# A change to a kernel

A Trainium2 kernel in raw Bass. Each change is traced through the code before it is run; then its result is given, and at the end why.

## The inputs

From the reference program:

~~~python
kernel_name = 'mk_seq_preln_d2_jaxref_r8_34ec51'
~~~

The reference program's inputs, by name, type and shape:

~~~text
L0_attn_x: float32 [4, 1024, 128]
L0_attn_norm_w: float32 [128]
L0_attn_in_proj_w: float32 [512, 128]
L0_attn_conv_w: float32 [256, 4]
L0_attn_conv_b: float32 [256]
L0_attn_x_proj_w: float32 [40, 256]
L0_attn_dt_proj_w: float32 [256, 8]
L0_attn_dt_proj_b: float32 [256]
L0_attn_A_log: float32 [256, 16]
L0_attn_D: float32 [256]
L0_attn_out_proj_w: float32 [128, 256]
L0_ffn_gate_w: float32 [128, 16]
L0_ffn_gate_b: float32 [16]
L0_ffn_ew1: float32 [16, 128, 256]
L0_ffn_ew3: float32 [16, 128, 256]
L0_ffn_ew2: float32 [16, 256, 128]
L0_ffn_sw1: float32 [2, 128, 256]
L0_ffn_sw3: float32 [2, 128, 256]
L0_ffn_sw2: float32 [2, 256, 128]
L1_attn_WQ: float32 [16, 8, 128]
L1_attn_WK: float32 [16, 8, 128]
L1_attn_WV: float32 [16, 8, 128]
L1_attn_WO: float32 [16, 128, 8]
L1_ffn_Wg: float32 [128, 8]
L1_ffn_bg: float32 [8]
L1_ffn_Wt: float32 [128, 1]
L1_ffn_bt: float32 [1]
L1_ffn_W1: float32 [8, 128, 512]
L1_ffn_b1: float32 [8, 512]
L1_ffn_W2: float32 [8, 512, 128]
L1_ffn_b2: float32 [8, 128]
~~~

## The kernel

This version passes the check below. Parts that the changes do not touch are left out, as marked.

~~~python
from contextlib import ExitStack
import concourse.bass as bass
from concourse import mybir
F32 = mybir.dt.float32
BF16 = mybir.dt.bfloat16
ALU = mybir.AluOpType
ACT = mybir.ActivationFunctionType
AX = mybir.AxisListType
P = 128
D = 128
BATCH, SEQ = 4, 1024
TOK = BATCH * SEQ
CH = 512
NCH = TOK // CH
CPB = SEQ // CH
NT = TOK // P
# ... lines 17 to 19 left out
STATE = 16
# ... lines 21 to 33 left out
    def sb(self, name, shape, dt=F32):
        return self.stack.enter_context(self.nc.sbuf_tensor(f"{self.name}_{name}", shape, dt))
    def ps(self, name, shape, dt=F32):
        return self.stack.enter_context(self.nc.psum_tensor(f"{self.name}_{name}", shape, dt))
    def sem(self, name):
        self.sems.append(self.nc.alloc_semaphore(f"{self.name}_{name}"))
        return self.sems[-1]
    def block(self):
        return self.nc.Block()
def waited(eng, passed):
    eng.sem_inc(passed, 1)
# ... lines 45 to 83 left out
        s_w = ph.sem("weights_loaded")
        s_x = [ph.sem(f"x_loaded{i}") for i in range(NCH)]
# ... lines 86 to 108 left out
        s_exp = ph.sem("exp_done")
# ... lines 110 to 114 left out
        s_st = [ph.sem(f"stored{i}") for i in range(2)]
# ... lines 116 to 310 left out
        ident = ph.sb("ident", [P, P])
# ... lines 312 to 326 left out
        p_o = ph.ps("p_o", [P, SEQ])
        s_w = ph.sem("weights_loaded")
        s_a = ph.sem("a_ready")
        s_c = [ph.sem(f"c_loaded{i}") for i in range(STATE)]
# ... lines 331 to 339 left out
        s_o = ph.sem("out_proj_done")
        s_x = ph.sem("residual_added")
        hold = ph.sem("wait_passed")
# ... lines 343 to 436 left out
            def _(pool):
                with pool.Fori(0, BATCH) as b:
                    for i in range(NIT):
                        blk, s = i // STATE, i % STATE
                        pool.wait_ge(s_scan, b * NIT + i + 1)
                        pool.wait_ge(s_c[s], b * 16 + 16)
                        pool.wait_ge(s_acc, b * NIT + max(i - 1, 0))
                        pool.tensor_tensor(hc[:, i % 2], h[:, i % 2], c_bc[:, s], ALU.mult).then_inc(s_hc, 1)
# ... lines 445 to 460 left out
        s_w = ph.sem("ones_loaded")
# ... lines 462 to 469 left out
        hold = ph.sem("wait_passed")
        with ph.block() as block:
            @block.sync
            def _(sp):
                sp.dma_start(ones[:], w["ones_over_d"]).then_inc(s_w, 16)
# ... lines 475 to 501 left out
            def _(dve):
                dve.memset(eps[:], EPS).then_inc(s_eps, 1)
                with dve.Fori(0, BATCH) as b:
                    seq = bass.ds(b * SEQ, SEQ)
                    dve.wait_ge(s_mean, b + 1)
                    dve.tensor_tensor(lnT[:, seq], xT[:, seq], p_mean[:], ALU.subtract).then_inc(s_xc, 1)
                    dve.wait_ge(s_rstd, b + 1)
                    dve.tensor_tensor(lnT[:, seq], lnT[:, seq], rstd[:], ALU.mult).then_inc(s_xn, 1)
def router0(nc, lnT, rows, weight, put, get, w, scratch):
    E, T = EXP0, NT
    U32 = mybir.dt.uint32
    with Phase(nc, "router") as ph:
# ... lines 514 to 516 left out
        before = ph.sb("before", [P, P], BF16)
# ... lines 518 to 530 left out
        add = ph.sb("add", [P, E], U32)
# ... lines 532 to 549 left out
        ident = ph.sb("ident", [P, P])
# ... lines 551 to 553 left out
        s_w = ph.sem("weights_loaded")
# ... lines 555 to 558 left out
        s_exp = ph.sem("exp_done")
# ... lines 560 to 600 left out
            def _(act):
                act.wait_ge(s_v, 3)
                act.activation(tmp[:], score[:], ACT.Exp).then_inc(s_exp, 1)
                for c in range(NCH):
                    act.wait_ge(s_turn, c + 1)
                    act.activation(rows[:, c * (CH // P):(c + 1) * (CH // P)], p_x[:, c % 2], ACT.Copy).then_inc(s_row, 1)
# ... lines 607 to 692 left out
def experts0(nc, xT, lnT, rows, weight, put, get, w, scratch):
    M = HID0 // P
# ... lines 695 to 699 left out
    with Phase(nc, "experts") as ph:
        ident = ph.sb("ident", [P, P])
# ... lines 702 to 713 left out
        p_t = ph.ps("p_t", [P, 2, CH // P, D])
# ... lines 715 to 717 left out
        s_w = [ph.sem(f"weights_loaded{i}") for i in range(2)]
        s_t = ph.sem("slots_turned")
        s_xs = ph.sem("turned_copied")
        s_up = ph.sem("up_done")
        s_silu = ph.sem("silu_done")
        s_g = ph.sem("gated_ready")
# ... lines 724 to 735 left out
        s_x = ph.sem("residual_added")
        last = EXP0 // 2 - 1
        def started(i, units):
            return not isinstance(i, int) or i * 4 >= units
        with ph.block() as block:
            @block.sync
            def _(sp):
                sp.dma_start(ws[:], w["ew"][EXP0:SLOTS0].rearrange("s p n -> p s n")).then_inc(s_id, 16)
                sp.dma_start(ident[:], w["ident"]).then_inc(s_id, 16)
                def load(e, s):
                    slots = scratch["slots"][0:NSLOT].rearrange("(e q p) d -> e p q d", p=P, e=EXP0)
                    sp.dma_start(xr[:, s], slots[bass.ds(e, 1)].rearrange("o p q d -> (o p) q d")).then_inc(s_xr[s], 16)
                    sp.dma_start(wts[:, s], w["ew"][bass.ds(e, 1)].rearrange("o p n -> p (o n)")).then_inc(s_w[s], 16)
                def store(e, c):
                    sp.wait_ge(s_yr, e * 2 + c + 1)
                    rows_of = scratch["y"][0:NSLOT].rearrange("(e q p) d -> e p q d", p=P, e=EXP0)
                    sp.dma_start(rows_of[bass.ds(e, 1), :, FIRST[c]:FIRST[c] + TILES[c]].rearrange("o p q d -> (o p) q d"),
                                 yr[:, c, 0:TILES[c]]).then_inc(s_yst[c], 16)
# ... lines 754 to 766 left out
            def _(pe):
# ... lines 768 to 784 left out
                def turn(i, v):
                    s, c = v // 2, v % 2
                    if c == 0:
                        pe.wait_ge(s_xr[s], i * 16 + 16)
                    if started(i, 2 - v):
                        pe.wait_ge(s_xs, i * 4 + v - 1)
                    for q in range(TILES[c]):
                        mm = pe.transpose(p_t[:, c, q], xr[:, s, FIRST[c] + q], ident[:])
                    mm.then_inc(s_t, 1)
# ... lines 794 to 815 left out
                def pair(i, first=False, final=False):
# ... lines 817 to 853 left out
            def _(act):
# ... lines 855 to 869 left out
                def pair(i, first=False):
# ... lines 871 to 890 left out
            def _(dve):
# ... lines 892 to 897 left out
                def shared_add(c):
                    dve.wait_ge(s_sy, c + 1)
                    xt = xT[:, c * CH:(c + 1) * CH]
# ... lines 901 to 917 left out
                def pair(i, final=False):
# ... lines 919 to 938 left out
                def residual(c):
                    dve.wait_ge(s_turn, c + 1)
                    dve.wait_ge(s_sx, NCH)
                    xt = xT[:, c * CH:(c + 1) * CH]
# ... lines 943 to 953 left out
            def _(pool):
                for t in range(NT):
                    for k in range(TOPK):
                        pool.indirect_dma_start(scratch["slots"], bass.IndirectOffsetOnAxis(ap=put[:, k, t:t + 1], axis=0),
                                                rows[:, t], None).then_inc(s_put, 16)
                for c in range(2):
                    pool.wait_ge(s_yst[c], 16 * EXP0)
                for t in range(NT):
                    for k in range(TOPK):
                        pool.indirect_dma_start(mine[:, k, t], None, scratch["y"],
                                                bass.IndirectOffsetOnAxis(ap=get[:, k, t:t + 1], axis=0)).then_inc(s_get[t // (CH // P)], 16)
HEADS, DH = 16, 8
GH = 4
GROUPS = HEADS // GH
UNITS = BATCH * GROUPS
KT = SEQ // P
VW = DH + 1
PARTS = 3
PAIRS = PARTS * PARTS
MROW = 96
SCALE = DH ** -0.5
MASKED = -1e30
def qkv(nc, lnT, w, scratch):
    with Phase(nc, "qkv") as ph:
# ... lines 978 to 984 left out
        s_w = ph.sem("weights_loaded")
# ... lines 986 to 989 left out
        s_mid = ph.sem("mid_cut")
# ... lines 991 to 993 left out
        s_st = [ph.sem(f"parts_stored{i}") for i in range(2)]
        s_vst = [ph.sem(f"v_stored{i}") for i in range(2)]
        with ph.block() as block:
            @block.sync
            def _(sp):
                sp.dma_start(wqk[:], w["wqk"]).then_inc(s_w, 16)
                sp.dma_start(wv[:], w["wv"]).then_inc(s_w, 16)
                with sp.Fori(0, BATCH) as b:
                    for c in range(CPB):
                        for j in range(2):
                            sp.wait_ge(s_cut, b * 4 + 2 * c + j + 1)
                            for a in range(PARTS + 2 * j):
                                sp.dma_start(scratch["parts"][j, bass.ds(b, 1), :, a, :, c * CH:(c + 1) * CH]
                                             .rearrange("o h r t -> (o h) r t"),
                                             parts[:, j, a % PARTS]).then_inc(s_st[j], 16)
                        sp.wait_ge(s_vc, b * 2 + c + 1)
                        sp.dma_start(scratch["v"][bass.ds(b, 1), :, :, c * (KT // CPB):(c + 1) * (KT // CPB)]
                                     .rearrange("o g p k n -> p (o g) k n"),
                                     vp[:, c].rearrange("p g k h v -> p g k (h v)")).then_inc(s_vst[c], 16)
                for j in range(2):
                    sp.wait_ge(s_st[j], 16 * (PARTS + 2 * j) * NCH)
                    sp.wait_ge(s_vst[j], 16 * BATCH)
            @block.tensor
            def _(pe):
                pe.wait_ge(s_w, 32)
                for g in range(NCH):
                    for j in range(2):
                        pe.wait_ge(s_rest, 2 * max(g - 1, 0) + j + 1 if g else 0)
                        pe.matmul(p_qk[:, j], wqk[:, j], lnT[:, g * CH:(g + 1) * CH], start=True, stop=True).then_inc(s_qk, 1)
                    pe.wait_ge(s_vc, g)
                    for t in range(CH // P):
                        mm = pe.matmul(p_v[:, t], lnT[:, g * CH + t * P:g * CH + (t + 1) * P], wv[:], start=True, stop=True)
                    mm.then_inc(s_v, 1)
            @block.scalar
            def _(act):
                act.wait_ge(s_one, 1)
                with act.Fori(0, BATCH) as b:
                    for c in range(CPB):
                        act.wait_ge(s_v, b * 2 + c + 1)
                        act.wait_ge(s_vst[c], b * 16)
                        for t in range(CH // P):
                            ins = act.activation(vp[:, c, :, t, :, 0:DH],
                                                 p_v[:, t].rearrange("p (g h v) -> p g h v", g=GROUPS, h=GH), ACT.Copy)
                        ins.then_inc(s_vc, 1)
            @block.vector
            def _(dve):
                dve.memset(vp[:], 1.0).then_inc(s_one, 1)
                with dve.Fori(0, NCH) as g:
                    for j in range(2):
                        n = g * 2 + j
                        dve.wait_ge(s_qk, n + 1)
                        dve.wait_ge(s_st[j], g * (16 * (PARTS + 2 * j)))
                        dve.tensor_copy(parts[:, j, 0], p_qk[:, j]).then_inc(s_hi, 1)
                        dve.wait_ge(s_hi, n + 1)
                        dve.wait_ge(s_cut, n)
                        dve.tensor_tensor(rest[:], p_qk[:, j], parts[:, j, 0], ALU.subtract).then_inc(s_rest, 1)
                        dve.wait_ge(s_rest, n + 1)
# ... lines 1051 to 1077 stand in the diff
        s_qset = ph.sem("query_stacks_zeroed")
        s_kset = ph.sem("key_stacks_set")
        s_mx0 = ph.sem("maxima_filled")
# ... lines 1081 to 1240 stand in the diff
                    dve.memset(qs[s][:].bitcast(mybir.dt.uint32), 0).then_inc(s_qset, 1)
# ... lines 1242 to 1269 stand in the diff
                    pool.memset(ks[s][:].bitcast(mybir.dt.uint32), 0).then_inc(s_kz, 1)
                pool.wait_ge(s_kz, 2)
# ... lines 1272 to 1347 stand in the diff
    E, T = EXP1, NT
    with Phase(nc, "router1") as ph:
        ident = ph.sb("ident", [P, P])
        gate_w = ph.sb("gate_w", [P, E + 1])
        gate_b = ph.sb("gate_b", [P, E + 1])
        b2 = ph.sb("b2", [E, D])
        logit = ph.sb("logit", [P, T, E + 1])
        top = ph.sb("top", [P, T])
# ... lines 1356 to 1361 left out
        p_lg = ph.ps("p_lg", [P, T, E + 1])
        p_t = ph.ps("p_t", [E, 2, CH])
        p_b = ph.ps("p_b", [P, 2, CH])
        s_w = ph.sem("weights_loaded")
# ... lines 1366 to 1369 left out
        s_t = ph.sem("turned")
        s_tc = ph.sem("turned_copied")
        s_b = ph.sem("bias_product")
        s_x = ph.sem("residual_added")
        with ph.block() as block:
            @block.sync
            def _(sp):
                for dst, src in ((ident, w["ident"]), (gate_w, w["gate1_w"]), (gate_b, w["gate1_b"]), (b2, w["b2"])):
                    sp.dma_start(dst[:], src).then_inc(s_w, 16)
            @block.tensor
            def _(pe):
                pe.wait_ge(s_w, 64)
# ... lines 1382 to 1385 left out
                for c in range(NCH):
                    if c >= 2:
                        pe.wait_ge(s_tc, c - 1)
                        pe.wait_ge(s_x, c - 1)
                    for t in range(CH // P):
                        mm = pe.transpose(p_t[:, c % 2, t * P:(t + 1) * P], tmp[:, c * (CH // P) + t], ident[:])
                    mm.then_inc(s_t, 1)
# ... lines 1393 to 1395 left out
            def _(act):
                act.wait_ge(s_v, 3)
                act.activation(tmp[:], score[:], ACT.Exp).then_inc(s_e, 1)
                act.activation(sig[:], logit[:, :, E], ACT.Exp, scale=-1.0).then_inc(s_e, 1)
            @block.vector
            def _(dve):
# ... lines 1402 to 1407 left out
                dve.wait_ge(s_w, 64)
# ... lines 1409 to 1427 left out
                for c in range(NCH):
                    dve.wait_ge(s_t, c + 1)
                    dve.tensor_copy(wt[:, c * CH:(c + 1) * CH], p_t[:, c % 2]).then_inc(s_tc, 1)
                    dve.wait_ge(s_b, c + 1)
                    xt = xT[:, c * CH:(c + 1) * CH]
                    dve.tensor_tensor(xt, xt, p_b[:, c % 2], ALU.add).then_inc(s_x, 1)
def experts1(nc, xT, lnT, wtok, w):
    F = HID1 // P
    NU = 2 * NCH
    with Phase(nc, "experts1") as ph:
        ident = ph.sb("ident", [P, P])
# ... lines 1439 to 1445 left out
        s_w = ph.sem("weights_loaded")
        s_zero = ph.sem("acc_zeroed")
        s_up = ph.sem("up_done")
        s_g = ph.sem("gelu_done")
        s_y = ph.sem("down_done")
        s_acc = ph.sem("accumulated")
        s_t = ph.sem("turned")
        s_x = ph.sem("residual_added")
        hold = ph.sem("wait_passed")
        with ph.block() as block:
            @block.sync
            def _(sp):
                sp.dma_start(ident[:], w["ident"]).then_inc(s_id, 16)
                sp.dma_start(b1[:], w["b1"]).then_inc(s_id, 16)
                with sp.Fori(0, EXP1 // 2) as i:
                    for s in range(2):
                        sp.wait_ge(s_y, i * NU)
                        sp.dma_start(wts[:, s], w["fw"][bass.ds(i * 2 + s, 1)].rearrange("o p n -> p (o n)")).then_inc(s_w, 16)
# ... lines 1464 to 1529 left out
        for part in range(3):
# ... lines 1531 to 1545 left out
def lay_out(inputs):
# ... lines 1547 to 1558 left out
    for part in range(3):
# ... lines 1560 to 1576 left out
    hk = HEADS * DH
    out["wqk"] = np.stack([i["L1_attn_WQ"].reshape(hk, D).T, i["L1_attn_WK"].reshape(hk, D).T], axis=1)
    out["wv"] = c(i["L1_attn_WV"].reshape(hk, D).T)
    out["wo"] = c(i["L1_attn_WO"].transpose(0, 2, 1).reshape(hk, D))
# ... lines 1581 to 1587 left out
def program(nc, w, scratch, yT, stages=("mamba", "moe0", "attn", "moe1"), x_in=None):
    with Phase(nc, "main") as main:
        xT = main.sb("xT", [P, TOK])
        if x_in is not None:
            with Phase(nc, "load") as ph:
                s_x = ph.sem("x_loaded")
                with ph.block() as block:
                    @block.sync
                    def _(sp):
                        sp.dma_start(xT[:], x_in).then_inc(s_x, 16)
                        sp.wait_ge(s_x, 16)
        if "mamba" in stages:
            with Phase(nc, "mamba") as ph:
                delta = ph.sb("delta", [P, BATCH, NBLK, SEQ])
                du = ph.sb("du", [P, BATCH, NBLK, SEQ])
                bc_split = ph.sb("bc_split", [P, TOK], BF16)
                mamba_prep(nc, xT, delta, du, bc_split, w["x"], w, scratch)
                mamba_scan(nc, xT, delta, du, bc_split, w, scratch)
        if "moe0" in stages:
            with Phase(nc, "moe0") as ph:
                lnT = ph.sb("lnT", [P, TOK])
                rows = ph.sb("rows", [P, NT, D])
# ... lines 1610 to 1612 left out
                layer_norm(nc, xT, lnT, w, "norm1")
                router0(nc, lnT, rows, weight, put, get, w, scratch)
                experts0(nc, xT, lnT, rows, weight, put, get, w, scratch)
        if "attn" in stages:
            with Phase(nc, "qkv_of") as ph:
# ... lines 1618 to 1625 stand in the diff
                wtok = ph.sb("wtok", [P, EXP1, NT])
                layer_norm(nc, xT, lnT, w, "norm3")
                router1(nc, xT, lnT, wtok, w)
                experts1(nc, xT, lnT, wtok, w)
        with Phase(nc, "store") as ph:
            s_y = ph.sem("y_stored")
            with ph.block() as block:
                @block.sync
                def _(sp):
                    sp.dma_start(yT, xT[:]).then_inc(s_y, 16)
                    sp.wait_ge(s_y, 16)
SCRATCH = {
# ... lines 1638 to 1644 stand in the diff
    import concourse.bacc as bacc
    from concourse.bass_utils import run_bass_kernel_spmd
    nc = bacc.Bacc("TRN2", target_bir_lowering=False, num_devices=1)
    arrays = {f"{k}_dram": v for k, v in {**lay_out(inputs), **shape_constants()}.items()}
    w = {k[:-5]: nc.dram_tensor(k, v.shape, mybir.dt.from_np(v.dtype), kind="ExternalInput").ap() for k, v in arrays.items()}
    scratch = {k: nc.dram_tensor(f"{k}_scratch", s, dt, kind="Internal").ap() for k, (s, dt) in SCRATCH.items()}
    yT = nc.dram_tensor("y_dram", (P, TOK), F32, kind="ExternalOutput").ap()
    program(nc, w, scratch, yT)
    got = run_bass_kernel_spmd(nc, [arrays], core_ids=[0]).results[0]["y_dram"]
    return np.ascontiguousarray(got.T).reshape(BATCH, SEQ, D)
~~~

## The check

Each version is built for the chip and then run in the instruction-level simulator with its race detector on. The run must end, and the outputs must be finite and agree with the reference within bounds. A version can fail by a data race, a semaphore race, a deadlock, NaN or inf, wrong values, a read of memory that it has not written, or a refusal by the build. The simulator fills memory that was never written with NaN and refuses most reads of bytes that still belong to an earlier tile.

## Change 1, to the kernel above

~~~diff
--- before.py
+++ after.py
@@ -1051,27 +1051,30 @@
                         dve.tensor_copy(parts[:, j, 1], rest[:]).then_inc(s_mid, 1)
                         dve.wait_ge(s_mid, n + 1)
                         dve.tensor_tensor(parts[:, j, 2], rest[:], parts[:, j, 1], ALU.subtract).then_inc(s_cut, 1)
-def attention(nc, w, scratch):
-    NMAX = GH * (KT + KT // 2)
-    NST = KT + KT // 2
-    LOADS = 16 * (3 + 3 + 1)
+def attention(nc, att, w, scratch):
+    HALF = KT // 2
+    NST = KT + HALF
+    NEXP = 2 * NST
+    LOADS = 16 * (PARTS * (CPB + 1) + 1)
+    LAST = UNITS - 1
     with Phase(nc, "attn") as ph:
+        ident = ph.sb("ident", [P, P])
         identb = ph.sb("identb", [P, P], BF16)
         mask_q = ph.sb("mask_q", [P, P], BF16)
         mask_k = ph.sb("mask_k", [P, P], BF16)
-        qs = [ph.sb(f"qs{i}", [P, GH, SEQ], BF16) for i in range(2)]
+        qs = [ph.sb(f"qs{i}", [P, CPB, GH, CH], BF16) for i in range(2)]
         ks = [ph.sb(f"ks{i}", [P, GH, SEQ], BF16) for i in range(2)]
         vs = [ph.sb(f"vs{i}", [P, KT, GH, VW]) for i in range(2)]
         mx = ph.sb("mx", [P, 2, GH, KT])
-        top = ph.sb("top", [P, GH * KT])
-        ntop = ph.sb("ntop", [P, GH * KT])
-        mrest = ph.sb("mrest", [P, GH * KT])
-        mparts = ph.sb("mparts", [P, PARTS, GH * KT], BF16)
-        mt = ph.sb("mt", [PARTS * GH * KT, P], BF16)
+        top = ph.sb("top", [P, GH, HALF])
+        ntop = ph.sb("ntop", [P, GH, HALF])
+        mrest = ph.sb("mrest", [P, GH, HALF])
+        mparts = ph.sb("mparts", [P, 2, PARTS, GH, HALF], BF16)
+        mt = ph.sb("mt", [PARTS * GH * HALF, 2, P], BF16)
         prob = ph.sb("prob", [P, 2, GH, CH])
         ob = ph.sb("ob", [P, 2, CH])
+        rden = ph.sb("rden", [P, HALF, GH, 1])
         p_m = ph.ps("p_m", [P, 3, CH])
-        p_t = p_m[0:PARTS * GH * KT, 0, 0:P // 2].bitcast(BF16)
         p_s = ph.ps("p_s", [P, 2, 2, CH])
         p_o = ph.ps("p_o", [P, CH])
         s_w = ph.sem("masks_loaded")
@@ -1081,160 +1084,196 @@
         s_po0 = ph.sem("out_bank_zeroed")
         s_load = [ph.sem(f"loaded{i}") for i in range(2)]
         s_qz = ph.sem("max_rows_zeroed")
-        s_mm = ph.sem("scores_for_max")
-        s_red = ph.sem("maxima_taken")
+        s_job = ph.sem("job_given")
+        s_done = ph.sem("job_done")
         s_m = ph.sem("max_step")
-        s_mid = ph.sem("max_mid_cut")
+        s_mp = ph.sem("max_parts_ready")
         s_kz = ph.sem("key_stacks_zeroed")
-        s_mp = ph.sem("max_parts_ready")
-        s_tr = ph.sem("max_turned")
-        s_mt = ph.sem("max_copied")
-        s_mrow = ph.sem("max_rows_loaded")
+        s_mrow = [ph.sem(f"max_rows_loaded{i}") for i in range(2)]
         s_st = ph.sem("scores_ready")
         s_exp = ph.sem("exp_done")
         s_pv = ph.sem("pv_done")
         s_ev = ph.sem("out_copied")
-        s_out = [ph.sem(f"out_stored{i}") for i in range(2)]
+        s_rec = ph.sem("denominators_inverted")
         hold = ph.sem("wait_passed")
+        steps = [(half, kt) for half in range(CPB) for kt in range((half + 1) * HALF)]
+        half_end = [t for t, (half, kt) in enumerate(steps) if kt == (half + 1) * HALF - 1]
+        def width(qt, c):
+            return min(CH, (qt + 1) * P - c * CH)
+        def first_query(half, kt):
+            return max(kt * P - half * CH, 0)
+        def maxima(half):
+            out = []
+            for qt in range(half * HALF, (half + 1) * HALF):
+                for c in range(half + 1):
+                    n = min(GH, CH // width(qt, c))
+                    out += [("max", half, qt, c, range(h, h + n)) for h in range(0, GH, n)]
+            return out
+        before = maxima(0) + [("rows", 0)] + maxima(1)
+        late = maxima(1)
+        beside = [("rows", 1), ("out", 1)] + maxima(0) + late[:9] + [("rows", 0)] + late[9:13] + [("out", 0)] + late[13:]
+        beside_first = [j for j in beside if j != ("out", 1)]
+        beside_last = [("rows", 1), ("out", 1), ("out", 0)]
+        def jobs_before(u):
+            if isinstance(u, int) and u == 0:
+                return len(before)
+            return u * len(beside) + len(before) - 1
+        def bank(jobs, k):
+            return (k - len(jobs)) % 3
+        def bank_free(jobs, k, start):
+            return start + (k - 2 if k >= 3 else bank(jobs, k) - 2)
         with ph.block() as block:
-            pairs = UNITS // 2
             @block.sync
             def _(sp):
-                for dst, src in ((identb, w["ident_bf16"]), (mask_q, w["mask_q"]), (mask_k, w["mask_k"])):
+                for dst, src in ((identb, w["ident_bf16"]), (mask_q, w["mask_q"]), (mask_k, w["mask_k"]), (ident, w["ident"])):
                     sp.dma_start(dst[:], src).then_inc(s_w, 16)
-                sp.wait_ge(s_qset, 2)
-                sp.wait_ge(s_kset, 1)
                 def load(u, s):
                     part = scratch["parts"].rearrange("j b (g h) a r t -> j (b g) (a r) h t", g=GROUPS)
                     for m in range(PARTS):
                         rows = slice(m * PARTS * DH, (m + 1) * PARTS * DH)
-                        for j, dst, first in ((0, qs[s], 0), (1, ks[s], m)):
-                            src = part[j, bass.ds(u, 1), first * DH:(first + PARTS) * DH]
-                            sp.dma_start(dst[rows], src.rearrange("o a h t -> (o a) h t")).then_inc(s_load[s], 16)
+                        src = part[1, bass.ds(u, 1), m * DH:(m + PARTS) * DH]
+                        sp.dma_start(ks[s][rows], src.rearrange("o a h t -> (o a) h t")).then_inc(s_load[s], 16)
+                        for half in range(CPB):
+                            src = part[0, bass.ds(u, 1), 0:PARTS * DH, :, half * CH:(half + 1) * CH]
+                            sp.dma_start(qs[s][rows, half], src.rearrange("o a h t -> (o a) h t")).then_inc(s_load[s], 16)
                     v = scratch["v"].rearrange("b g p k n -> (b g) p k n")
                     sp.dma_start(vs[s][:].rearrange("p k h v -> p k (h v)"),
                                  v[bass.ds(u, 1)].rearrange("o p k n -> (o p) k n")).then_inc(s_load[s], 16)
-                def max_rows(u, s):
-                    sp.wait_ge(s_mt, u + 1)
-                    for a in range(PARTS):
-                        sp.dma_start(qs[s][MROW + a:MROW + a + 1].rearrange("a h (t p) -> a (h t) p", p=P),
-                                     mt[a * GH * KT:(a + 1) * GH * KT]).then_inc(s_mrow, 16)
-                def store(u, half):
-                    sp.wait_ge(s_ev, u * 2 + half + 1)
-                    out = scratch["o"].rearrange("u h v t -> u h v t")
-                    for h in range(GH):
-                        sp.dma_start(out[bass.ds(u, 1), h, :, half * CH:(half + 1) * CH].rearrange("o v t -> (o v) t"),
-                                     ob[32 * h:32 * h + VW, half]).then_inc(s_out[half], 16)
+                sp.wait_ge(s_qset, 2)
+                sp.wait_ge(s_kset, 1)
                 load(0, 0)
-                max_rows(0, 0)
-                def unit(u, s, last):
-                    if not last:
-                        sp.wait_ge(s_pv, u * NST)
-                        load(u + 1, 1 - s)
-                    store(u, 0)
-                    if not last:
-                        max_rows(u + 1, 1 - s)
-                    store(u, 1)
-                with sp.Fori(0, pairs - 1) as i:
-                    unit(i * 2, 0, False)
-                    unit(i * 2 + 1, 1, False)
-                unit(UNITS - 2, 0, False)
-                unit(UNITS - 1, 1, True)
-                for half in range(2):
-                    sp.wait_ge(s_out[half], 16 * GH * UNITS)
-            maxima = [(qt, c, h) for qt in range(KT) for c in range(qt // (KT // 2) + 1) for h in range(GH)]
-            steps = [(half, kt) for half in range(CPB) for kt in range((half + 1) * KT // 2)]
-            def width(qt, c):
-                return min(CH, (qt + 1) * P - c * CH)
-            def first_query(half, kt):
-                return max(kt * P - half * CH, 0)
+                load(1, 1)
+                with sp.Fori(0, UNITS // 2 - 1) as i:
+                    for s in range(2):
+                        u = i * 2 + s + 2
+                        sp.wait_ge(s_pv, (u - 1) * NST)
+                        load(u, s)
             @block.tensor
             def _(pe):
-                pe.wait_ge(s_w, 48)
+                pe.wait_ge(s_w, 64)
                 pe.wait_ge(s_po0, 1)
-                def max_product(u, s, n, pair_of):
-                    qt, c, h = maxima[n]
-                    if n == 0:
-                        pe.wait_ge(s_load[s], (pair_of + 1) * LOADS)
-                        pe.wait_ge(s_qz, u + 1)
-                        pe.wait_ge(s_mt, u)
-                    pe.wait_ge(s_red, u * NMAX + max(n - 2, 0))
-                    wd = width(qt, c)
-                    diagonal = (qt + 1) * P - c * CH <= CH
-                    mm = pe.matmul(p_m[:, n % 3, 0:wd], qs[s][:, h, qt * P:(qt + 1) * P],
-                                   ks[s][:, h, c * CH:c * CH + wd], start=True, stop=not diagonal)
-                    if diagonal:
-                        mm = pe.matmul(p_m[:, n % 3, wd - P:wd], identb[:], mask_q[:], start=False, stop=True)
-                    mm.then_inc(s_mm, 1)
-                def turn(u):
-                    pe.wait_ge(s_mp, u + 1)
-                    pe.transpose(p_t, mparts[:].rearrange("p a n -> p (a n)"), identb[:]).then_inc(s_tr, 1)
+                def give(job, u, s, jobs, k, start, loads):
+                    x = bank(jobs, k)
+                    if not isinstance(start, int) or bank_free(jobs, k, start) > 0:
+                        pe.wait_ge(s_done, bank_free(jobs, k, start))
+                    if job[0] == "rows":
+                        half = job[1]
+                        pe.wait_ge(s_mp, (u + (1 - half)) * 2 + half + 1)
+                        pe.transpose(p_m[0:PARTS * GH * HALF, x, 0:P // 2].bitcast(BF16),
+                                     mparts[:, half].rearrange("p a h t -> p (a h t)"), identb[:]).then_inc(s_job, 1)
+                    elif job[0] == "out":
+                        half = job[1]
+                        pe.wait_ge(s_ev, (u - half) * 2 + half + 1)
+                        for t in range(HALF):
+                            mm = pe.transpose(p_m[:, x, t * P:(t + 1) * P], ob[:, half, t * P:(t + 1) * P], ident[:])
+                        mm.then_inc(s_job, 1)
+                    else:
+                        _, half, qt, c, heads = job
+                        if job == before[0]:
+                            pe.wait_ge(s_load[1 - s], loads * LOADS)
+                            pe.wait_ge(s_qz, u + 2)
+                        wd = width(qt, c)
+                        diagonal = (qt + 1) * P - c * CH <= CH
+                        for n, h in enumerate(heads):
+                            mm = pe.matmul(p_m[:, x, n * wd:(n + 1) * wd], qs[1 - s][:, half, h, qt % HALF * P:(qt % HALF + 1) * P],
+                                           ks[1 - s][:, h, c * CH:c * CH + wd], start=True, stop=not diagonal)
+                            if diagonal:
+                                mm = pe.matmul(p_m[:, x, (n + 1) * wd - P:(n + 1) * wd], identb[:], mask_q[:], start=False, stop=True)
+                        mm.then_inc(s_job, 1)
                 def scores(u, s, t, pair):
                     half, kt = steps[t]
                     q0 = first_query(half, kt)
                     k = 2 * t + pair
-                    if k == 0:
-                        pe.wait_ge(s_mrow, u * 48 + 48)
-                    pe.wait_ge(s_exp, u * 2 * NST + max(k - 1, 0))
+                    if kt == 0 and pair == 0:
+                        pe.wait_ge(s_mrow[half], u * 48 + 48)
+                    if not isinstance(u, int) or u * NEXP + k >= 2:
+                        pe.wait_ge(s_exp, u * NEXP + k - 1)
                     for j in range(2):
                         h = 2 * pair + j
                         on_diagonal = kt * P >= half * CH
                         mm = pe.matmul(p_s[:, pair, j, 0:CH - q0], ks[s][:, h, kt * P:(kt + 1) * P],
-                                       qs[s][:, h, half * CH + q0:(half + 1) * CH], start=True, stop=not on_diagonal)
+                                       qs[s][:, half, h, q0:CH], start=True, stop=not on_diagonal)
                         if on_diagonal:
                             mm = pe.matmul(p_s[:, pair, j, 0:P], identb[:], mask_k[:], start=False, stop=True)
                     mm.then_inc(s_st, 1)
-                def values(u, s, t):
+                def values(u, s, t, between):
                     half, kt = steps[t]
                     q0 = first_query(half, kt)
-                    if kt == 0:
+                    if kt == 0 and (not isinstance(u, int) or 2 * u + half > 0):
                         pe.wait_ge(s_ev, u * 2 + half)
-                    pe.wait_ge(s_exp, u * 2 * NST + 2 * t + 2)
+                    pe.wait_ge(s_exp, u * NEXP + 2 * t + 2)
                     for h in range(GH):
+                        if h == GH // 2:
+                            between()
                         mm = pe.matmul(p_o[32 * h:32 * h + VW, q0:CH], vs[s][:, kt, h], prob[:, t % 2, h, 0:CH - q0],
-                                       start=(kt == 0), stop=(kt == (half + 1) * KT // 2 - 1))
+                                       start=(kt == 0), stop=(kt == (half + 1) * HALF - 1))
                     mm.then_inc(s_pv, 1)
-                def unit(i, s, last):
-                    u = i * 2 + s
-                    ahead = 0
+                def unit(u, s, jobs, loads):
+                    start = jobs_before(u)
+                    n_max = sum(width(j[2], j[3]) * len(j[4]) for j in jobs if j[0] == "max")
+                    spent = [0, 0]
+                    cols = [CH - first_query(*step) for step in steps]
+                    def some(t, point):
+                        if t == 0 and point < 3:
+                            return
+                        ahead = sum(cols[:t]) + cols[t] * point / 4 - cols[0]
+                        due = ahead / (sum(cols) - cols[0]) * n_max if t >= 1 else 0
+                        while spent[0] < len(jobs):
+                            job = jobs[spent[0]]
+                            if job[0] == "max":
+                                if spent[1] >= due:
+                                    return
+                                spent[1] += width(job[2], job[3]) * len(job[4])
+                            elif job == ("out", 1) and t < 1 or job == ("out", 0) and t < half_end[0] + 3:
+                                return
+                            give(job, u, s, jobs, spent[0], start, loads)
+                            spent[0] += 1
                     for t in range(NST):
                         scores(u, s, t, 0)
+                        some(t, 1)
                         scores(u, s, t, 1)
+                        some(t, 2)
                         if t:
-                            values(u, s, t - 1)
-                        if not last:
-                            while ahead < NMAX * (t - 1) // (NST - 2) and ahead < NMAX:
-                                max_product(u + 1, 1 - s, ahead, i + s)
-                                ahead += 1
-                    values(u, s, NST - 1)
-                    if not last:
-                        turn(u + 1)
-                for n in range(NMAX):
-                    max_product(0, 0, n, 0)
-                turn(0)
-                with pe.Fori(0, pairs - 1) as i:
-                    unit(i, 0, False)
-                    unit(i, 1, False)
-                unit(pairs - 1, 0, False)
-                unit(pairs - 1, 1, True)
+                            values(u, s, t - 1, lambda: some(t, 3))
+                        elif not isinstance(u, int) or u:
+                            values(u - 1, 1 - s, NST - 1, lambda: None)
+                        some(t, 4 if t else 3)
+                    while spent[0] < len(jobs):
+                        give(jobs[spent[0]], u, s, jobs, spent[0], start, loads)
+                        spent[0] += 1
+                for k, job in enumerate(before):
+                    give(job, -1, 1, before, k, 0, 1)
+                unit(0, 0, beside_first, 1)
+                with pe.Fori(0, UNITS // 2 - 1) as i:
+                    unit(i * 2 + 1, 1, beside, i + 2)
+                    unit(i * 2 + 2, 0, beside, i + 2)
+                unit(LAST, 1, beside_last, 0)
+                values(LAST, 1, NST - 1, lambda: None)
+                give(("out", 1), UNITS, 0, [("out", 1)], 0, jobs_before(LAST) + len(beside_last), 0)
             @block.scalar
             def _(act):
+                def copy_out(u, half):
+                    act.wait_ge(s_pv, u * NST + half_end[half] + 1)
+                    if not isinstance(u, int) or u:
+                        act.wait_ge(s_rec, u * 2 + half - 1)
+                    act.activation(ob[:, half], p_o[:], ACT.Copy).then_inc(s_ev, 1)
                 def unit(u):
                     for t, (half, kt) in enumerate(steps):
                         q0 = first_query(half, kt)
                         for pair in range(2):
-                            k = 2 * t + pair
-                            act.wait_ge(s_st, u * 2 * NST + k + 1)
-                            if pair == 0:
-                                act.wait_ge(s_pv, u * NST + max(t - 1, 0))
+                            act.wait_ge(s_st, u * NEXP + 2 * t + pair + 1)
+                            if pair == 0 and (not isinstance(u, int) or u * NST + t >= 2):
+                                act.wait_ge(s_pv, u * NST + t - 1)
                             act.activation(prob[:, t % 2, 2 * pair:2 * pair + 2, 0:CH - q0], p_s[:, pair, :, 0:CH - q0],
                                            ACT.Exp, scale=SCALE).then_inc(s_exp, 1)
-                        if kt == (half + 1) * KT // 2 - 1:
-                            act.wait_ge(s_pv, u * NST + t + 1)
-                            act.wait_ge(s_out[half], u * (16 * GH))
-                            act.activation(ob[:, half], p_o[:], ACT.Copy).then_inc(s_ev, 1)
-                with act.Fori(0, UNITS) as u:
+                        if t == half_end[0] + 1:
+                            copy_out(u, 0)
+                        if t == 0 and (not isinstance(u, int) or u):
+                            copy_out(u - 1, 1)
+                unit(0)
+                with act.Fori(1, UNITS) as u:
                     unit(u)
+                copy_out(LAST, 1)
             @block.vector
             def _(dve):
                 for s in range(2):
@@ -1242,28 +1281,58 @@
                 dve.memset(p_o[:], 0.0).then_inc(s_po0, 1)
                 dve.memset(mx[:], FILL).then_inc(s_mx0, 1)
                 dve.wait_ge(s_mx0, 1)
-                def find(u):
-                    for n, (qt, c, h) in enumerate(maxima):
-                        dve.wait_ge(s_mm, u * NMAX + n + 1)
-                        dve.tensor_reduce(mx[:, c, h, qt:qt + 1], p_m[:, n % 3, 0:width(qt, c)], AX.X, ALU.max).then_inc(s_red, 1)
-                    dve.wait_ge(s_red, (u + 1) * NMAX)
-                    halves = mx[:].rearrange("p c h t -> p c (h t)")
-                    dve.tensor_tensor(top[:], halves[:, 0], halves[:, 1], ALU.max).then_inc(s_m, 1)
-                    dve.wait_ge(s_m, u * 4 + 1)
-                    dve.wait_ge(s_tr, u)
+                def cut(q, half, done):
+                    dve.wait_ge(s_done, done)
+                    tiles = slice(half * HALF, (half + 1) * HALF)
+                    dve.tensor_tensor(top[:], mx[:, 0, :, tiles], mx[:, 1, :, tiles], ALU.max).then_inc(s_m, 1)
+                    dve.wait_ge(s_m, q * 5 + 1)
                     dve.tensor_scalar(ntop[:], top[:], -1.0, None, ALU.mult).then_inc(s_m, 1)
-                    dve.tensor_scalar(mparts[:, 0], top[:], -1.0, None, ALU.mult).then_inc(s_m, 1)
-                    dve.wait_ge(s_m, u * 4 + 3)
-                    dve.tensor_tensor(mrest[:], ntop[:], mparts[:, 0], ALU.subtract).then_inc(s_m, 1)
-                    dve.wait_ge(s_m, u * 4 + 4)
-                    dve.tensor_copy(mparts[:, 1], mrest[:]).then_inc(s_mid, 1)
-                    dve.wait_ge(s_mid, u + 1)
-                    dve.tensor_tensor(mparts[:, 2], mrest[:], mparts[:, 1], ALU.subtract).then_inc(s_mp, 1)
-                    dve.wait_ge(s_tr, u + 1)
-                    dve.wait_ge(s_mrow, u * 48)
-                    dve.tensor_copy(mt[:], p_t).then_inc(s_mt, 1)
-                with dve.Fori(0, UNITS) as u:
-                    find(u)
+                    dve.tensor_scalar(mparts[:, half, 0], top[:], -1.0, None, ALU.mult).then_inc(s_m, 1)
+                    dve.wait_ge(s_m, q * 5 + 3)
+                    dve.tensor_tensor(mrest[:], ntop[:], mparts[:, half, 0], ALU.subtract).then_inc(s_m, 1)
+                    dve.wait_ge(s_m, q * 5 + 4)
+                    dve.tensor_copy(mparts[:, half, 1], mrest[:]).then_inc(s_m, 1)
+                    dve.wait_ge(s_m, q * 5 + 5)
+                    dve.tensor_tensor(mparts[:, half, 2], mrest[:], mparts[:, half, 1], ALU.subtract).then_inc(s_mp, 1)
+                def do(job, u, jobs, k, start):
+                    x = bank(jobs, k)
+                    dve.wait_ge(s_job, start + k + 1)
+                    if job[0] == "rows":
+                        half = job[1]
+                        v = u + (1 - half)
+                        if not isinstance(v, int) or v:
+                            dve.wait_ge(s_mrow[half], v * 48)
+                        dve.tensor_copy(mt[:, half], p_m[0:PARTS * GH * HALF, x, 0:P // 2].bitcast(BF16)).then_inc(s_done, 1)
+                    elif job[0] == "out":
+                        half = job[1]
+                        v = u - half
+                        turned = p_m[:, x].rearrange("p (t h v) -> p t h v", t=HALF, h=GH)
+                        if not isinstance(start, int) or start > jobs_before(0) + len(beside_first):
+                            dve.wait_ge(s_done, start)
+                        dve.reciprocal(rden[:], turned[:, :, :, DH:VW]).then_inc(s_rec, 1)
+                        dve.wait_ge(s_rec, v * 2 + half + 1)
+                        dve.tensor_tensor(att[:, bass.ds(v, 1), half * HALF:(half + 1) * HALF].rearrange("p o t (h v) -> p (o t) h v", h=GH),
+                                          turned[:, :, :, 0:DH], rden[:].to_broadcast([P, HALF, GH, DH]), ALU.mult).then_inc(s_done, 1)
+                    else:
+                        _, half, qt, c, heads = job
+                        wd, n = width(qt, c), len(heads)
+                        dve.tensor_reduce(mx[:, c, heads[0]:heads[0] + n, qt:qt + 1],
+                                          p_m[:, x, 0:n * wd].rearrange("p (h w) -> p h w", h=n), AX.X, ALU.max).then_inc(s_done, 1)
+                def work(u, jobs):
+                    start = jobs_before(u)
+                    for k, job in enumerate(jobs):
+                        do(job, u, jobs, k, start)
+                        if job[0] == "max" and job == maxima(job[1])[-1]:
+                            cut(u * 2 + 2 + job[1], job[1], start + k + 1)
+                for k, job in enumerate(before):
+                    do(job, -1, before, k, 0)
+                    if job[0] == "max" and job == maxima(job[1])[-1]:
+                        cut(job[1], job[1], k + 1)
+                work(0, beside_first)
+                with dve.Fori(1, LAST) as u:
+                    work(u, beside)
+                work(LAST, beside_last)
+                do(("out", 1), UNITS, [("out", 1)], 0, jobs_before(LAST) + len(beside_last))
             @block.gpsimd
             def _(pool):
                 for s in range(2):
@@ -1272,76 +1341,77 @@
                 for s in range(2):
                     ins = pool.memset(ks[s][MROW:MROW + PARTS], 1.0)
                 ins.then_inc(s_kset, 1)
-                def zero(u, s, first):
-                    if not first:
-                        pool.wait_ge(s_pv, (u - 1) * NST)
-                        waited(pool, hold)
+                def zero(s):
                     pool.memset(qs[s][MROW:MROW + PARTS].bitcast(mybir.dt.uint32), 0).then_inc(s_qz, 1)
+                def max_rows(s, half, done):
+                    pool.wait_ge(s_done, done)
+                    for a in range(PARTS):
+                        n = GH * HALF
+                        pool.dma_start(qs[s][MROW + a:MROW + a + 1, half].rearrange("a h (t p) -> a (h t) p", p=P),
+                                       mt[a * n:(a + 1) * n, half]).then_inc(s_mrow[half], 16)
                 pool.wait_ge(s_qset, 2)
-                zero(0, 0, True)
-                zero(1, 1, True)
-                with pool.Fori(1, pairs) as i:
-                    zero(i * 2, 0, False)
-                    zero(i * 2 + 1, 1, False)
-def attention_out(nc, xT, w, scratch):
+                zero(0)
+                zero(1)
+                max_rows(0, 0, before.index(("rows", 0)) + 1)
+                max_rows(0, 1, jobs_before(0) + 1)
+                max_rows(1, 0, jobs_before(0) + beside_first.index(("rows", 0)) + 1)
+                def unit(u, s):
+                    pool.wait_ge(s_pv, u * NST)
+                    waited(pool, hold)
+                    zero(1 - s)
+                    max_rows(s, 1, jobs_before(u) + 1)
+                    max_rows(1 - s, 0, jobs_before(u) + beside.index(("rows", 0)) + 1)
+                with pool.Fori(0, UNITS // 2 - 1) as i:
+                    unit(i * 2 + 1, 1)
+                    unit(i * 2 + 2, 0)
+                max_rows(1, 1, jobs_before(LAST) + 1)
+def attention_out(nc, xT, att, w):
     with Phase(nc, "attn_out") as ph:
+        ident = ph.sb("ident", [P, P])
         wo = ph.sb("wo", [P, D])
-        num = ph.sb("num", [P, BATCH, SEQ])
-        den = ph.sb("den", [P, BATCH, HEADS * SEQ // P])
-        rden = ph.sb("rden", [P, BATCH, HEADS * SEQ // P])
-        rbc = ph.sb("rbc", [P, BATCH, SEQ])
-        att = ph.sb("att", [P, 2, SEQ])
-        p_o = ph.ps("p_o", [P, 2, SEQ])
+        turned = ph.sb("turned", [P, 2, CH])
+        p_t = ph.ps("p_t", [P, 2, CH])
+        p_o = ph.ps("p_o", [P, 2, CH])
         s_w = ph.sem("weights_loaded")
-        s_den = ph.sem("denominators_loaded")
-        s_rec = ph.sem("reciprocals_ready")
-        s_rst = ph.sem("reciprocals_stored")
-        s_num = [ph.sem(f"numerators_loaded{i}") for i in range(BATCH)]
-        s_att = ph.sem("divided")
+        s_t = ph.sem("turned")
+        s_c = ph.sem("turned_copied")
         s_o = ph.sem("projected")
         s_x = ph.sem("residual_added")
-        o_heads = scratch["o"].rearrange("(b g) h v t -> b (g h) v t", b=BATCH)
         with ph.block() as block:
             @block.sync
             def _(sp):
                 sp.dma_start(wo[:], w["wo"]).then_inc(s_w, 16)
-                for b in range(BATCH):
-                    for h in range(HEADS):
-                        sp.dma_start(den[KT * h:KT * (h + 1), b], o_heads[b, h, DH].rearrange("(k p) -> k p", p=P)).then_inc(s_den, 16)
-                for b in range(BATCH):
-                    for h in range(HEADS):
-                        sp.dma_start(num[DH * h:DH * (h + 1), b], o_heads[b, h, 0:DH]).then_inc(s_num[b], 16)
-                sp.wait_ge(s_rec, 1)
-                for b in range(BATCH):
-                    sp.dma_start(scratch["r"][b].rearrange("h (k p) -> (h k) p", p=P), rden[:, b]).then_inc(s_rst, 16)
-                sp.wait_ge(s_rst, 16 * BATCH)
-                for b in range(BATCH):
-                    for h in range(HEADS):
-                        sp.dma_start(rbc[DH * h:DH * (h + 1), b], scratch["r"][b, h:h + 1].to_broadcast([DH, SEQ])).then_inc(s_num[b], 16)
+                sp.dma_start(ident[:], w["ident"]).then_inc(s_w, 16)
             @block.tensor
             def _(pe):
-                pe.wait_ge(s_w, 16)
-                for b in range(BATCH):
-                    pe.wait_ge(s_att, b + 1)
-                    if b >= 2:
-                        pe.wait_ge(s_x, b - 1)
-                    for c in range(CPB):
-                        mm = pe.matmul(p_o[:, b % 2, c * CH:(c + 1) * CH], wo[:], att[:, b % 2, c * CH:(c + 1) * CH], start=True, stop=True)
-                    mm.then_inc(s_o, 1)
+                pe.wait_ge(s_w, 32)
+                for c in range(NCH + 1):
+                    if c < NCH:
+                        b, half = c // CPB, c % CPB
+                        if c >= 2:
+                            pe.wait_ge(s_c, c - 1)
+                        for t in range(CH // P):
+                            mm = pe.transpose(p_t[:, c % 2, t * P:(t + 1) * P],
+                                              att[:, b * GROUPS:(b + 1) * GROUPS, half * (CH // P) + t], ident[:])
+                        mm.then_inc(s_t, 1)
+                    if c:
+                        pe.wait_ge(s_c, c)
+                        if c >= 3:
+                            pe.wait_ge(s_x, c - 2)
+                        pe.matmul(p_o[:, (c - 1) % 2], wo[:], turned[:, (c - 1) % 2], start=True, stop=True).then_inc(s_o, 1)
+            @block.scalar
+            def _(act):
+                for c in range(NCH):
+                    act.wait_ge(s_t, c + 1)
+                    if c >= 2:
+                        act.wait_ge(s_o, c - 1)
+                    act.activation(turned[:, c % 2], p_t[:, c % 2], ACT.Copy).then_inc(s_c, 1)
             @block.vector
             def _(dve):
-                dve.wait_ge(s_den, 16 * BATCH * HEADS)
-                dve.reciprocal(rden[:], den[:]).then_inc(s_rec, 1)
-                for b in range(BATCH + 1):
-                    if b < BATCH:
-                        dve.wait_ge(s_num[b], 16 * 2 * HEADS)
-                        if b >= 2:
-                            dve.wait_ge(s_o, b - 1)
-                        dve.tensor_tensor(att[:, b % 2], num[:, b], rbc[:, b], ALU.mult).then_inc(s_att, 1)
-                    if b:
-                        dve.wait_ge(s_o, b)
-                        xt = xT[:, (b - 1) * SEQ:b * SEQ]
-                        dve.tensor_tensor(xt, xt, p_o[:, (b - 1) % 2], ALU.add).then_inc(s_x, 1)
+                for c in range(NCH):
+                    dve.wait_ge(s_o, c + 1)
+                    xt = xT[:, c * CH:(c + 1) * CH]
+                    dve.tensor_tensor(xt, xt, p_o[:, c % 2], ALU.add).then_inc(s_x, 1)
 EXP1, HID1 = 8, 512
 THRESHOLD = 0.125
 def router1(nc, xT, lnT, wtok, w):
@@ -1618,8 +1688,10 @@
                 lnT = ph.sb("lnT", [P, TOK])
                 layer_norm(nc, xT, lnT, w, "norm2")
                 qkv(nc, lnT, w, scratch)
-            attention(nc, w, scratch)
-            attention_out(nc, xT, w, scratch)
+            with Phase(nc, "attn_of") as ph:
+                att = ph.sb("att", [P, UNITS, KT, GH * DH])
+                attention(nc, att, w, scratch)
+                attention_out(nc, xT, att, w)
         if "moe1" in stages:
             with Phase(nc, "moe1") as ph:
                 lnT = ph.sb("lnT", [P, TOK])
@@ -1638,7 +1710,6 @@
     "u": ((BATCH, P, NBLK, SEQ), F32), "zs": ((BATCH, P, NBLK, SEQ), F32), "c": ((BATCH, STATE, SEQ), F32),
     "parts": ((2, BATCH, HEADS, PARTS + 2, DH, SEQ), BF16), "v": ((BATCH, GROUPS, P, KT, GH * VW), F32),
     "slots": ((NSLOT + TOPK * TOK, D), F32), "y": ((NSLOT + 1, D), F32),
-    "o": ((UNITS, GH, VW, SEQ), F32), "r": ((BATCH, HEADS, SEQ), F32),
 }
 def kernel(**inputs):
     import numpy as np
~~~

### Trace

1. Hunks in order.
   - `attention` gains `att`. `qs` becomes [P, CPB, GH, CH], and `mparts` and `mt` get a half axis. `ob` stays and `rden` is new. `p_t` as an alias goes.
   - Semaphores: `s_job`, `s_done`, `s_mrow[2]` and `s_rec` replace `s_mm`, `s_red`, `s_tr`, `s_mt` and `s_out`.
   - Sync loads up to two units ahead. PE works a job list over the three `p_m` banks. ACT delays `copy_out`.
   - DVE runs `cut`, `do` and `work`. Pool zeroes the maximum rows and issues the row DMAs.
   - `attention_out` transposes `att`, projects and adds. The caller adds the phase `attn_of`. The scratch `o` and `r` go.

2. List lengths. `maxima(0)` gives 1+2+4+4 = 11 jobs and `maxima(1)` gives 5+6+8+8 = 27. So `before` is 39, `beside` 42, `beside_first` 41 and `beside_last` 3. `jobs_before(0)` = 39, `jobs_before(1)` = 42+38 = 80 = 39+41, and `jobs_before(15)` = 668. The counts join without a gap.

3. Does a new list reuse a bank too early? Every list ends on banks 0, 1, 2. With 41 jobs, k=0 takes bank 1, last used by job start-2, so it needs `s_done` >= start-1. `bank_free` gives start+1-2, the same number. From k=3 it gives start+k-2, which is job k-3. The last single job takes bank 2 and waits for 671. The banks are ordered.

4. Loads. One load is 3·3+1 = 10 DMAs, or 160. `unit(0,0,beside_first,1)` waits for 160 on `s_load[1]`. At i=6, unit 14 waits for 8·160 on `s_load[1]`, the load of unit 15. Overwriting slot s for unit u waits for `(u - 1) * NST`, so unit u-2 has finished its scores and values. The full increment is awaited, as the Trainium skill's DMA page requires for landed data.

5. Maximum rows. Pool unit 1 waits for `s_pv` 12, zeroes slot 0 and makes `s_qz` 3; PE in unit 1 asks for u+2 = 3. The row DMA for half 0 starts after `rows 0` is done. The remaining `maxima(1)` jobs read only half 1 of `qs`, so they meet no new row. `mt[:, half]` is overwritten after `s_mrow[half]` reaches v·48. `scores` asks for u·48+48 at t=0 and t=4. Pool covers units 1 to 14 in the loop and unit 15 half 1 after it.

6. Can PE and ACT wait on each other? At t=0 PE issues both scores, then `values(u-1, 11)`. ACT does both exps and then `copy_out(u-1, 1)`, which raises `s_ev` to 2u. `values(u, 0)` at t=1 needs 2u. At t=5 ACT exps both pairs and copies half 0; PE issued those scores before `values(4)`, which needs 2u+1. `out 0` is allowed from t=6. `rows 1` goes out at t=0, before the t=4 wait. No cycle appears.

7. `ob` reuse: `copy_out(u,0)` waits for `s_rec` 2u-1, the reciprocal of (u-1, 0), which follows its transposes. `copy_out(u,1)` waits for 2u, which is (u-1, 1). Both are ordered.

8. `cut` temporaries. `top` and `ntop` readers are awaited by `q * 5 + 3` and `+ 4`. The last reader of `mrest` raises `s_mp`; PE waits for it before the rows job and DVE waits for that job before the next cut. So each same-engine overwrite here is ordered.

9. `rden` has one slot, written by `reciprocal` and read by the multiply that raises `s_done`. Is every multiply finished before the next reciprocal?
   - In the loop, `out 1` at k=1 waits for `s_done` >= start, covering the earlier `out 0`.
   - `out 0` at k=27 has the same wait, which does not cover k=1. However, the cut after k=12 waits for start+13, so it is covered.
   - In `beside_last`, start is 668. `out 1` is k=1 and its multiply makes `s_done` 670. `out 0` is k=2, with no cut between, and waits only for 668.

10. Other chains that might cover 670:
   - DVE waits for `s_job` 671. PE gives that job after `bank_free` = 668+2-2 = 668 and `s_ev` 31.
   - ACT raises `s_ev` to 31 after `s_rec` 29.
   - `s_rec` 30 is awaited by DVE, but it precedes the multiply.
   - Pool asks for 669, and `scores` depends on that through `s_mrow[1]`.
   - The only waits for at least 670 are those for 671, after this pair.
   So multiply (14, half 1) reads `rden` and reciprocal (15, half 0) overwrites it as the very next DVE datapath instruction, with no semaphore between.

11. Does queue order close it? The Trainium skill's VectorE page says the per-op DRAIN is no data-visibility fence and shows read-after-write failing without a wait. For write-after-read the skill does not say. The unchanged `qkv` code spends `dve.wait_ge(s_cut, n)` solely before overwriting `rest`, whose last reader is a DVE instruction. The start wait on `rden` has the same purpose.

12. Numbers of the output path. `p_o` is zeroed over all 128 partitions, so `ob` is finite. The turned bank is (t, h, 32) per token, with column 8 as the denominator. After the second transpose the rows are g, h, v, matching `wo`.

13. `attention_out`. Chunk c=7 waits for `s_c` 6 for `p_t[1]`. Its matmul at c=8 waits for `s_c` 8 and `s_x` 6. ACT at c=7 waits for `s_o` 6. All match two-slot reuse. The transpose input [128, 4, 32] is one strided free pattern starting at partition 0.

14. Space: `p_m` 3, `p_s` 4 and `p_o` 1 make 8 banks. `att` adds 16 KiB, with no pressure on SBUF from the printed tiles.

15. Weighing. Values, counts and progress hold. The one open access is the overwrite of `rden` in the last unit, unordered by semaphore on every schedule. Whether it counts depends on how same-engine write-after-read is treated; the explicit waits elsewhere suggest that it does. The forecast is a data race, with real doubt.

Verdict before the run: it fails with a data race (chance of passing: 46 in 100).

### Result

The version was refused by the build.

~~~text
AssertionError: matmul: the stationary operand (lhsT) lowers to [[4096, 128], [256, 4], [1, 32]], which must be a [K, M] pattern with exactly one free dimension (got 3 dims including the partition dim); slice or rearrange lhsT so its free dims merge (the compiler back end: "RHS AP can only have one free dimension")
  line 1723, in kernel: program(nc, w, scratch, yT)
  line 1694, in program: attention_out(nc, xT, att, w)
  line 1385, in attention_out: @block.tensor
  line 1394, in _: mm = pe.transpose(p_t[:, c % 2, t * P:(t + 1) * P],
~~~

## Trying a fix

The message refuses the stationary operand of `pe.transpose` in `attention_out`: [4096, 128] is the partition dim, [256, 4] the four units of a batch, and [1, 32] the GH * DH values of one unit. The change allocates `att` as [P, UNITS, KT, GH * DH], so units lie KT * 32 = 256 elements apart and one token tile's values only 32 are adjacent. Since 256 is not 32, the two free dims cannot merge into the 128 that the transpose needs. A repair can put the four units of one token tile side by side. Storing KT before UNITS makes the unit step 32, which merges, and keeps the write offset linear in the loop's unit `v`; splitting UNITS into batch and group would not. The allocation, the write and the read must change together.

~~~diff
--- before.py
+++ after.py
@@ -1312,5 +1312,5 @@
                         dve.reciprocal(rden[:], turned[:, :, :, DH:VW]).then_inc(s_rec, 1)
                         dve.wait_ge(s_rec, v * 2 + half + 1)
-                        dve.tensor_tensor(att[:, bass.ds(v, 1), half * HALF:(half + 1) * HALF].rearrange("p o t (h v) -> p (o t) h v", h=GH),
+                        dve.tensor_tensor(att[:, half * HALF:(half + 1) * HALF, bass.ds(v, 1)].rearrange("p t o (h v) -> p (o t) h v", h=GH),
                                           turned[:, :, :, 0:DH], rden[:].to_broadcast([P, HALF, GH, DH]), ALU.mult).then_inc(s_done, 1)
                     else:
@@ -1393,5 +1393,5 @@
                         for t in range(CH // P):
                             mm = pe.transpose(p_t[:, c % 2, t * P:(t + 1) * P],
-                                              att[:, b * GROUPS:(b + 1) * GROUPS, half * (CH // P) + t], ident[:])
+                                              att[:, half * (CH // P) + t, b * GROUPS:(b + 1) * GROUPS].rearrange("p g n -> p (g n)"), ident[:])
                         mm.then_inc(s_t, 1)
                     if c:
@@ -1690,5 +1690,5 @@
                 qkv(nc, lnT, w, scratch)
             with Phase(nc, "attn_of") as ph:
-                att = ph.sb("att", [P, UNITS, KT, GH * DH])
+                att = ph.sb("att", [P, KT, UNITS, GH * DH])
                 attention(nc, att, w, scratch)
                 attention_out(nc, xT, att, w)
~~~

The transpose now reads 128 adjacent elements, one free dim, in the order group, head, value that `wo` expects. The size of `att` is unchanged, and the write keeps its three free dims with a tile step of 512. The new risk is the permuting rearrange around the dynamic unit slice. The larger one is a fault hidden by the refusal: in `beside_last`, the reciprocal overwrites `rden` with no wait on the previous multiply, which may be reported as a race. Chance of passing: 52 in 100.

The patched version failed with a data race.

~~~text
RaceCondition: Single-core race (core 0)
WRITE(attn_rden) without proper synchronization with prior op READ(attn_rden) which is DVE instruction #1845, but this WRITE is only synchronized with DVE instructions through #1844.
Prior Instruction I-7239 : DVE TensorTensor wait:S[attn_denominators_inverted]>=30 out=[dt.float32@attn_of_att_set+2496:[[4096, 128], [512, 4], [1, 32]]] in=[dt.float32@attn_p_m_set+512:[[1536, 128], [32, 16], [1, 8]], dt.float32@attn_rden_set:[[16, 128], [1, 16], [0, 8]]] op=AluOpType.mult  update:S[attn_job_done]++1
Current Instruction I-7242 : DVE Reciprocal wait:S[attn_job_done]>=668 out=[dt.float32@attn_rden_set:[[16, 128], [1, 16]]] in=[dt.float32@attn_p_m_set+1032:[[1536, 128], [32, 16]]]  update:S[attn_denominators_inverted]++1
~~~

### A second try, on top of the first

The first fault is gone: the kernel builds, and a race that the refusal hid now shows, the one of trace steps 9 and 10. I-7239 is the multiply of `("out", 1)` in `beside_last`: `att` offset 2496 is 4 * 512 + 14 * 32, unit 14 half 1, and `p_m` offset 512 is bank 1. It reads `rden` and is DVE instruction #1845. I-7242 is the reciprocal of `("out", 0)`, from bank 2, and overwrites `rden`. Its wait is `start`, 668, while jobs 0 and 1 of the list bring `s_done` to 669 and 670, so 668 leaves the multiply uncovered. A repair can wait for every earlier job of the list: `start + k`, here 670. This one line serves every list; elsewhere a cut or k = 0 hid the slip.

~~~diff
--- before.py
+++ after.py
@@ -1309,5 +1309,5 @@
                         turned = p_m[:, x].rearrange("p (t h v) -> p t h v", t=HALF, h=GH)
                         if not isinstance(start, int) or start > jobs_before(0) + len(beside_first):
-                            dve.wait_ge(s_done, start)
+                            dve.wait_ge(s_done, start + k)
                         dve.reciprocal(rden[:], turned[:, :, :, DH:VW]).then_inc(s_rec, 1)
                         dve.wait_ge(s_rec, v * 2 + half + 1)
~~~

With `start + k` the reciprocal of unit 15 half 0 waits for 670, which the multiply itself raises. Each increment counted comes from an earlier DVE instruction, so the wait cannot deadlock, and the list before `beside_last` keeps its counts. The last single job has k = 0 and still waits for 671. The remaining risk lies in parts that the race may have kept from running: `attention_out`, the later phases and the comparison of values. Chance of passing: 86 in 100.

The patched version passed the check.

The pass confirms both repairs together: the build takes the new layout, and the detector accepts `start + k`. The patched version was not run on a chip. The patch cures both faults, but elsewhere `start + k` also holds the reciprocal until the preceding job is done, which the overwrite of `rden` does not need there. "elsewhere a cut or k = 0 hid the slip" is false: `("out", 1)` has k = 1, and `start` already covered its last reader.

## Why change 1 failed

The build's rule decides the first fault: outside `DoubleRow`, a stationary operand has exactly one free dimension once its free dims have merged. Before the change, `att` was [P, 2, SEQ], was never transposed, and fed the matmul as adjacent columns.

The check's rule decides the second: an overwrite must be ordered after the last read, also within DVE. Before the change, one `reciprocal` wrote all of `rden`, so no slot was reused.

On a chip. The build refuses this version, so no program exists and nothing reaches a chip.

The trace in hindsight. Step 13 went wrong. It reached the faulty operand, wrote "The transpose input [128, 4, 32] is one strided free pattern", and closed it. The declaration of `att` and the slice gave both steps. The older transposes pass tiles with a single free dimension, such as `tmp[:, c * (CH // P) + t]`, and `mparts` is flattened by a rearrange that does merge.

Steps 9 and 10 found the race on `rden`, and the run after the first try reported it. The forecast named a real fault, but the refusal by the build came first. Step 11 left open whether the order of the queue is enough for this overwrite; for the check it is not.

Step 6 puts ACT's copy of half 0 at t=5, which is false: `if t == half_end[0] + 1`, with `half_end[0]` = 3, makes it t=4. Its conclusion about progress holds: the patched version ran to its end.

To carry over. When a change feeds a matmul or transpose a slice that skips an inner axis of a new tensor, write the stationary operand out as [step, count] pairs. Check that the free pairs merge into one: here the outer step would have to equal 32, and it is 256. When a single slot is reused by one engine, check in every job list, the short last one included, that some wait ahead of each overwrite counts the last reader. It need not be the wait directly in front: at k=27 of `beside` the wait in the cut does it.
